# A change to a kernel

A Trainium2 kernel in Tile for eight cores. Each change is traced through the code before it is run; then its result is given, and at the end why.

## The inputs

From the reference program:

~~~python
kernel_name = 'mk_conv_seq_d2_conv_nchw64_80d3bd'
~~~

The reference program's inputs, by name, type and shape, before any split over the cores:

~~~text
x: bfloat16 [16, 64, 128, 128]
L0_conv_w1: bfloat16 [64, 64, 20, 20]
L1_conv_w1: bfloat16 [64, 64, 3, 3]
L1_conv_w2: bfloat16 [64, 64, 3, 3]
L1_conv_bn0_g: bfloat16 [64]
L1_conv_bn0_b: bfloat16 [64]
L1_conv_bn0_m: bfloat16 [64]
L1_conv_bn0_v: bfloat16 [64]
L1_conv_bn1_g: bfloat16 [64]
L1_conv_bn1_b: bfloat16 [64]
L1_conv_bn1_m: bfloat16 [64]
L1_conv_bn1_v: bfloat16 [64]
L1_conv_bn2_g: bfloat16 [64]
L1_conv_bn2_b: bfloat16 [64]
L1_conv_bn2_m: bfloat16 [64]
L1_conv_bn2_v: bfloat16 [64]
L1_conv_prelu1_a: bfloat16 [64]
L1_conv_prelu2_a: bfloat16 [64]
~~~

## The kernel

This version passes the check below. Lines that stand in the diff are not repeated here, as marked.

~~~python
from contextlib import ExitStack
import ml_dtypes
import numpy as np
from concourse import mybir
from concourse.bass import AP, Dst, RemoteDMATransfer
from concourse.libnrt import (
    PhysicalAddress,
    get_dma_mask_from_physical,
    logical_to_physical_core_id,
)
N = 128
K1 = 20
def _gauss_matrix(n):
    t = np.arange(-4, 5, dtype=np.float64)
    k = np.exp(-0.5 * t * t)
    k /= k.sum()
    g = np.zeros((n, n))
    for o in range(n):
        for i in range(9):
            g[o, min(max(o + i - 4, 0), n - 1)] += k[i]
    return g
def _tables():
    n = np.arange(N)
# ... lines 24 to 30 stand in the diff
        psi = b + 2 * np.pi * (k1 + k)[None, :] / N
# ... lines 32 to 44 stand in the diff
    c, s = np.cos(ang) @ g.T, np.sin(ang) @ g.T
    phi = (np.einsum('ab,cd->acbd', c[:K1], c[:K1]) - np.einsum('ab,cd->acbd', s[:K1], s[:K1])
           - np.einsum('ab,cd->acbd', s[1:], c[1:]) - np.einsum('ab,cd->acbd', c[1:], s[1:]))
    phi = phi.reshape(K1 * K1, N, N) / (N * N)
    return t1, r, phi, _gauss_matrix(16), _gauss_matrix(64)
G8 = [list(range(8))]
BF = mybir.dt.bfloat16
F32 = mybir.dt.float32
# ... lines 53 to 59 stand in the diff
    "L1_conv_bn1_g", "L1_conv_bn1_b", "L1_conv_bn1_m", "L1_conv_bn1_v",
    "L1_conv_bn2_g", "L1_conv_bn2_b", "L1_conv_bn2_m", "L1_conv_bn2_v",
    "L1_conv_prelu1_a", "L1_conv_prelu2_a",
]
def input_shard_spec():
    return {"x": (("core_a", "core_b", "hbm"), None, None, None)}
def _peer(arm, r):
    lg = arm.logical - arm.logical % 8 + r
    ph = logical_to_physical_core_id(lg, arm.node_id_4)
    pa = PhysicalAddress.from_phys(ph, node_id=arm.node_id_4)
    return pa, get_dma_mask_from_physical(int(arm) % 128, ph)
def _peer_mask_to(arm, r):
    lg = arm.logical - arm.logical % 8 + r
    return get_dma_mask_from_physical(logical_to_physical_core_id(lg, arm.node_id_4), int(arm) % 128)
def _a2a_masks(arm):
    reach = [_peer(arm, r)[1] for r in range(8)]
    free = list(range(16))
    out = [0] * 8
    for r in sorted(range(8), key=lambda r: bin(reach[r]).count("1")):
        pick = [e for e in free if reach[r] >> e & 1][:2]
        out[r] = sum(1 << e for e in pick)
        free = [e for e in free if e not in pick]
    return out
def kernel(tc, ins, outs):
    nc = tc.nc
    out = outs[0]
    x, w1 = ins["x"], ins["L0_conv_w1"]
# ... lines 87 to 118 stand in the diff
        wl = [keep.tile([128, 3, 2, 2, 64], BF, name=f"wl{i}") for i in range(2)]
        wc = [keep.tile([64, 64, 3, 3], BF, name=f"wc{i}") for i in range(2)]
        wr = [keep.tile([64, 3, 3, 64], BF, name=f"wr{i}") for i in range(2)]
        sc = keep.tile([128, 20], F32, name="sc")
# ... lines 123 to 170 stand in the diff
        nc.vector.tensor_mul(q3, s3, P3[:, :, 2])
        nc.vector.tensor_sub(t3, P3[:, :, 1], q3)
        s0, s1, s2 = (sc[:, i : i + 1] for i in range(3))
        t0, tb1, tb2 = (sc[:, i : i + 1] for i in range(3, 6))
        a1, a2 = P[:, 12:13], P[:, 13:14]
        gg = sc[:, 10:12]
        nc.vector.tensor_scalar(gg, P[:, 12:14], 1.0, None, ALU.is_le)
        nc.vector.tensor_scalar(gg, gg, 2.0, -1.0, ALU.mult, ALU.add)
        g1, g2 = sc[:, 10:11], sc[:, 11:12]
        s1g, t1g, s2g, t2g, xs, xo = (sc[:, i : i + 1] for i in range(12, 18))
        nc.vector.tensor_mul(s1g, s1, g1)
        nc.vector.tensor_mul(t1g, tb1, g1)
        nc.vector.tensor_mul(s2g, s2, g2)
        nc.vector.tensor_mul(t2g, tb2, g2)
# ... lines 185 to 408 stand in the diff
                            cc.wait_inc(credit, 2, block_collective=True)
# ... lines 410 to 417 stand in the diff
~~~

## The check

Each version is built for the chip and then run in the instruction-level simulator with its race detector on. The run must end, and the outputs must be finite and agree with the reference within bounds. A version can fail by a data race, a semaphore race, a deadlock, NaN or inf, wrong values, a read of memory that it has not written, or a refusal by the build. The simulator fills memory that was never written with NaN and refuses most reads of bytes that still belong to an earlier tile. Tile gives a tile its slot at its first write; tiles of one tag take their slots in the order in which the code first writes them, while other ready work may be reordered; a deadlock over slots is found when the kernel is built.

## Change 1, to the kernel above

~~~diff
--- before.py
+++ after.py
@@ -24,7 +24,9 @@
     k = np.arange(K1)
     a = 2 * np.pi * np.outer(n, k) / N
     t1 = np.concatenate([np.cos(a), np.sin(a)], 1)
-    r = np.zeros((N, K1, 2, 3, K1))
+    t1 = t1.reshape(64, 2, 40)
+    t1 = np.concatenate([t1, t1], 0)
+    r = np.zeros((N, K1, 2, 2, K1))
     b = 2 * np.pi * np.outer(n, k) / N
     neg = (-k) % K1
     for k1 in range(K1):
@@ -32,13 +34,11 @@
         R = [np.cos(b) - np.sin(psi), -np.sin(b) - np.cos(psi)]
         for cs in range(2):
             p, q = 0.5 * R[cs], 0.5 * R[cs][:, neg]
-            if k1 in (0, 10):
-                r[:, k1, cs, 1] = p + q
-                r[:, k1, cs, 2] = p - q
-            else:
-                r[:, k1, cs, 0] = p
-                r[:, k1, cs, 1] = q
-                r[:, k1, cs, 2] = -q
+            if k1 <= 10:
+                r[:, k1, cs] += p[:, None]
+            if k1 in (0, 10) or k1 > 10:
+                r[:, k1, cs, 0] += q
+                r[:, k1, cs, 1] -= q
     g = _gauss_matrix(N)
     kk = np.arange(K1 + 1)
     ang = 2 * np.pi * np.outer(kk, n) / N
@@ -53,7 +53,17 @@
 ET = mybir.EngineType
 ACTF = mybir.ActivationFunctionType
 ALU = mybir.AluOpType
-BASE = [(5 * j) >> 1 for j in range(8)]
+ST, UN = 26, 29
+def _modes():
+    cols = []
+    for j in range(8):
+        for u in range(ST if j < 7 else UN):
+            k = ST * j + u
+            a, b = divmod(k, K1)
+            na, nb = (-a) % K1, (-b) % K1
+            cols.append(k)
+            cols.append(-1 if na * K1 + nb == k or a == 0 else na * K1 + nb)
+    return cols + [-1, -1]
 NS = 3
 VECS = [
     "L1_conv_bn0_g", "L1_conv_bn0_b", "L1_conv_bn0_m", "L1_conv_bn0_v",
@@ -87,32 +97,37 @@
     def const(name, a):
         return nc.inline_tensor(np.ascontiguousarray(a, dtype=np.float32).astype(ml_dtypes.bfloat16), name=name)
     t1_np, r_np, phi_np, gb, gc = _tables()
-    cols = list(range(33)) + list(range(96, 128))
-    basis_np = phi_np[:, :, cols].reshape(4, 100, N, 65).transpose(1, 2, 0, 3)
+    basis_np = np.zeros((424, N, 66))
+    for i, m in enumerate(_modes()):
+        if m >= 0:
+            basis_np[i, :, 0:33] = phi_np[m][:, 0:33]
+            basis_np[i, :, 34:66] = phi_np[m][:, 96:128]
+    basis_np = basis_np.reshape(4, 106, N, 66).transpose(1, 2, 0, 3)
     bd_np = np.zeros((128, 128))
     bd_np[:64, :64] = gc.T
     bd_np[64:, 64:] = gc.T
-    gsel_np = np.zeros((128, 2, 4, 8))
+    gsel_np = np.zeros((4, 8, 2, 2, 2, 4, 2, 8))
     for q in range(4):
-        for b in range(16):
-            for par in range(2):
-                gsel_np[32 * q + b, par, q] = gb[par::2, b]
-    c_t1 = const("c_t1", t1_np)
-    c_rt = const("c_rt", r_np.reshape(128, 2400))
+        for s in range(2):
+            for b in range(16):
+                for par in range(2):
+                    gsel_np[q, b // 2, s, b % 2, par, q, s] = gb[par::2, b]
+    c_t1 = const("c_t1", t1_np.reshape(128, 80))
+    c_rt = const("c_rt", r_np.reshape(128, 1600))
     c_basis = const("c_basis", basis_np)
-    c_misc = const("c_misc", np.concatenate([np.eye(128), bd_np, gsel_np.reshape(128, 64)], 1))
+    c_misc = const("c_misc", np.concatenate([np.eye(128), bd_np, gsel_np.reshape(128, 128)], 1))
     es = ExitStack()
     with es:
         keep = es.enter_context(tc.sbuf_pool(name="keep", bufs=1))
         psum = es.enter_context(tc.psum_pool(name="psum", bufs=1))
         def pa_(tag="pa", bufs=4):
             return psum.tile([128, 512], F32, name="p_" + tag, tag=tag, bufs=bufs)
-        basis = keep.tile([100, N, 4, 65], BF, name="basis")
-        stg = [keep.tile([128, 8, 128], BF, name=f"stg{i}") for i in range(6)]
-        misc = keep.tile([128, 320], BF, name="misc")
+        basis = keep.tile([106, N, 4, 66], BF, name="basis")
+        stg = [keep.tile([128, 4 if i < 2 else 8, 128], BF, name=f"stg{i}") for i in range(7)]
+        misc = keep.tile([128, 384], BF, name="misc")
         ident, bdg = misc[:, 0:128], misc[:, 128:256]
-        gsel = misc[:, 256:320].rearrange("p (a n) -> p a n", a=2)
-        t1 = keep.tile([128, 40], BF, name="t1")
+        gsel = misc[:, 256:384].rearrange("p (a n) -> p a n", a=2)
+        t1 = keep.tile([128, 2, 40], BF, name="t1")
         V = keep.tile([14, 64], BF, name="V")
         V2 = keep.tile([14, 128], BF, name="V2")
         P = keep.tile([128, 14], F32, name="P")
@@ -123,48 +138,76 @@
         xc = keep.tile([128, 66], BF, name="xc")
         hc = keep.tile([128, 65], BF, name="hc")
         c2 = keep.tile([128, 64], BF, name="c2")
-        zt = keep.tile([100, 512], BF, name="zt")
+        zt = keep.tile([106, 512], BF, name="zt")
         tmps = [keep.tile([128, 4, 2, 35], F32, name=f"tmp{i}") for i in range(2)]
+        man = tc.manual_schedule()
+        man.__enter__()
         l0cm = tc.sbuf_pool(name="l0", bufs=1)
         l0 = l0cm.__enter__()
-        xt = l0.tile([128, 128, 128], BF, name="xt")
-        S1 = l0.tile([128, 128, 40], BF, name="S1")
-        rt = l0.tile([128, 20, 2, 60], BF, name="rt")
-        Wt = l0.tile([128, 64, 3, 20], BF, name="Wt")
-        Wn = l0.tile([128, 64, 3, 20], BF, name="Wn")
-        Xs = l0.tile([128, 8, 2, 60], BF, name="Xs")
-        X1 = l0.tile([128, 8, 2, 60], BF, name="X1")
-        Yb = l0.tile([128, 15, 64], BF, name="Yb")
-        Zs = l0.tile([128, 8, 60], BF, name="Zs")
-        Z2 = l0.tile([128, 400], BF, name="Z2")
-        zz = l0.tile([128, 512], BF, name="zz")
-        nc.scalar.dma_start(out=t1[:], in_=c_t1[:])
+        xt = l0.tile([128, 64, 2, 128], BF, name="xt")
+        S1 = l0.tile([128, 40, 128], BF, name="S1")
+        rt = l0.tile([128, 20, 2, 40], BF, name="rt")
+        Wt = l0.tile([128, 64, 49], BF, name="Wt")
+        Xs = l0.tile([128, 8, 2, 2, UN], BF, name="Xs")
+        X1 = l0.tile([128, 8, 2, 2, UN], BF, name="X1")
+        Yb = l0.tile([128, 8, 64], BF, name="Yb")
+        Zs = l0.tile([128, 8, 64], BF, name="Zs")
+        Z2 = l0.tile([128, 424], BF, name="Z2")
+        nc.scalar.dma_start(out=t1[:].rearrange("p a b -> p (a b)"), in_=c_t1[:])
         nc.scalar.dma_start(out=misc[:], in_=c_misc[:])
         for i, wname in enumerate(["L1_conv_w1", "L1_conv_w2"]):
             nc.scalar.dma_start(out=wc[i][:].rearrange("o i a b -> o (i a b)"), in_=ins[wname].rearrange("o i a b -> o (i a b)"))
         for i, v in enumerate(VECS):
-            nc.gpsimd.dma_start(out=V[i : i + 1, :], in_=ins[v].rearrange("(a c) -> a c", a=1))
-        xv = x.rearrange("b c h w -> h (b c) w")
-        for k in range(8):
-            nc.sync.dma_start(out=xt[:, 16 * k : 16 * k + 16, :], in_=xv[:, 16 * k : 16 * k + 16, :])
-        nc.sync.dma_start(out=rt[:].rearrange("p a b c -> p (a b c)"), in_=c_rt[:])
+            eng = nc.gpsimd if i < 9 else nc.scalar
+            eng.dma_start(out=V[i : i + 1, :], in_=ins[v].rearrange("(a c) -> a c", a=1))
+        xv = x.rearrange("b c (h p) w -> b h c (p w)", p=2)
+        chunks = [(b, 16 * k, 16) for k in range(3) for b in range(2)] + [(0, 48, 16), (1, 48, 8), (1, 56, 8)]
+        for n, (b, c0, cn) in enumerate(chunks):
+            nc.sync.dma_start(out=xt[64 * b : 64 * b + 64, c0 : c0 + cn].rearrange("p c a w -> p c (a w)"), in_=xv[b, :, c0 : c0 + cn, :])
+            if n == 5:
+                nc.sync.dma_start(out=rt[:].rearrange("p a b c -> p (a b c)"), in_=c_rt[:])
+        w1f = w1.rearrange("i o a b -> i o (a b)")
         for arm in tc.SwitchCoreId([ET.SP], 128):
-            b0 = BASE[arm.logical % 8]
-            wf = w1.rearrange("i o a b -> i o (a b)")
-            nc.sync.dma_start(out=Wt[0:64].rearrange("p o a b -> p o (a b)"), in_=wf[:, :, b0 * 20 : b0 * 20 + 60])
-            for t in range(3):
-                r = (20 - b0 - t) % 20
-                nc.sync.dma_start(out=Wn[64:128, :, t, :], in_=w1[:, :, r, :])
+            k0 = ST * (arm.logical % 8)
+            ex = [k - k0 for k in range(20, 220, 20) if 0 <= k - k0 < UN]
+            lo = min([20] + [28 - u for u in ex])
+            nc.sync.dma_start(out=Wt[0:64, :, 0:UN], in_=w1f[:, :, k0 : k0 + UN])
+            if k0 == 0:
+                nc.sync.dma_start(out=Wt[64:128, :, 28:48], in_=w1f[:, :, 0:20])
+                nc.sync.dma_start(out=Wt[64:128, :, 8:28], in_=w1f[:, :, 380:400])
+            else:
+                nc.sync.dma_start(out=Wt[64:128, :, lo:49], in_=w1f[:, :, 372 - k0 + lo : 421 - k0])
         for k in range(16):
             nc.sync.dma_start(out=basis[:, 8 * k : 8 * k + 8], in_=c_basis[:, 8 * k : 8 * k + 8])
+        s1n = [0]
+        def stage1(n):
+            b, c0, cn = chunks[n]
+            for h in range(0, cn, 8):
+                ps = pa_("pa")
+                for j in range(8):
+                    for p in range(2):
+                        nc.tensor.matmul(ps[:, 40 * j : 40 * j + 40], lhsT=xt[64 * b : 64 * b + 64, c0 + h + j, p, :], rhs=t1[64 * b : 64 * b + 64, p, :], start=p == 0, stop=p == 1)
+                bc = 64 * b + c0 + h
+                dst = S1[:, :, bc : bc + 8].rearrange("p k n -> p n k")
+                src = ps[:, 0:320].rearrange("p (n k) -> p n k", n=8)
+                (nc.scalar.copy if s1n[0] % 2 else nc.vector.tensor_copy)(dst, src)
+                s1n[0] += 1
+        eps = sc[:, 9:10]
+        nc.vector.memset(eps, 1e-5)
+        nc.vector.memset(Z2[:, 422:424], 0.0)
+        nc.vector.memset(xc[:], 0.0)
+        for i in range(2):
+            nc.gpsimd.memset(wl[i][:], 0.0)
+            nc.gpsimd.tensor_copy(wr[i][:], wc[i][:].rearrange("o i a b -> o b a i"))
+        for n in range(4):
+            stage1(n)
         pv = pa_("pb")
         nc.vector.tensor_copy(V2[:, 0:64], V[:])
         nc.vector.tensor_copy(V2[:, 64:128], V[:])
         nc.tensor.matmul(pv[:, 0:14], lhsT=V2[:], rhs=ident[0:14, 0:14], start=True, stop=True)
         nc.vector.tensor_copy(P[:], pv[:, 0:14])
         P3 = P[:, 0:12].rearrange("p (k f) -> p k f", k=3)
-        s3, t3, q3, eps = sc[:, 0:3], sc[:, 3:6], sc[:, 6:9], sc[:, 9:10]
-        nc.vector.memset(eps, 1e-5)
+        s3, t3, q3 = sc[:, 0:3], sc[:, 3:6], sc[:, 6:9]
         nc.scalar.activation(q3, P3[:, :, 3], ACTF.Sqrt, bias=eps)
         nc.vector.reciprocal(q3, q3)
         nc.vector.tensor_mul(s3, q3, P3[:, :, 0])
@@ -185,224 +228,242 @@
         nc.vector.tensor_mul(xs, s0, g2)
         nc.vector.tensor_mul(xo, s0, tb2)
         nc.vector.tensor_sub(xo, t0, xo)
+        nc.vector.tensor_scalar(xc[:, 1:65], xc[:, 1:65], t0, None, ALU.add)
         for i in range(2):
-            nc.gpsimd.memset(wl[i][:], 0.0)
-            nc.gpsimd.tensor_copy(wr[i][:], wc[i][:].rearrange("o i a b -> o b a i"))
-            wcv = wr[i][:]
+            pA, pB = pa_("pb"), pa_("pb")
+            idn = ident[0:64, 0:64]
             for kx in range(3):
-                pw = pa_("pb")
-                idn = ident[0:64, 0:64]
-                nc.tensor.matmul(pw[:, 0:64], lhsT=wcv[:, kx, 0:2, :].rearrange("p a i -> p (a i)"), rhs=idn, start=True, stop=True)
-                nc.tensor.matmul(pw[:, 64:128], lhsT=wcv[:, kx, 1:3, :].rearrange("p a i -> p (a i)"), rhs=idn, start=True, stop=True)
-                nc.tensor.matmul(pw[0:64, 128:192], lhsT=wcv[:, kx, 2, :], rhs=idn, start=True, stop=True)
-                nc.tensor.matmul(pw[64:128, 128:192], lhsT=wcv[:, kx, 0, :], rhs=idn, start=True, stop=True)
-                for dst, src, h in (
-                    (wl[i][:, kx, 0, 0, :], pw[:, 0:64], slice(0, 128)),
-                    (wl[i][:, kx, 1, 1, :], pw[:, 64:128], slice(0, 128)),
-                    (wl[i][0:64, kx, 1, 0, :], pw[0:64, 128:192], slice(0, 64)),
-                    (wl[i][64:128, kx, 0, 1, :], pw[64:128, 128:192], slice(64, 128)),
-                ):
-                    if i:
-                        nc.vector.tensor_scalar(dst, src, g1[h], None, ALU.mult)
-                    else:
-                        nc.vector.tensor_copy(dst, src)
-        nc.vector.memset(xc[:], 0.0)
-        nc.vector.tensor_scalar(xc[:, 1:65], xc[:, 1:65], t0, None, ALU.add)
+                wk = wr[i][:, kx]
+                c = slice(64 * kx, 64 * kx + 64)
+                d = slice(192 + 64 * kx, 256 + 64 * kx)
+                nc.tensor.matmul(pA[:, c], lhsT=wk[:, 0:2, :].rearrange("p a i -> p (a i)"), rhs=idn, start=True, stop=True)
+                nc.tensor.matmul(pA[:, d], lhsT=wk[:, 1:3, :].rearrange("p a i -> p (a i)"), rhs=idn, start=True, stop=True)
+                nc.tensor.matmul(pB[0:64, c], lhsT=wk[:, 2, :], rhs=idn, start=True, stop=True)
+                nc.tensor.matmul(pB[64:128, c], lhsT=wk[:, 0, :], rhs=idn, start=True, stop=True)
+            f, lo, hi = slice(0, 128), slice(0, 64), slice(64, 128)
+            for dst, src, h in (
+                (wl[i][:, :, 0, 0, :], pA[:, 0:192], f),
+                (wl[i][:, :, 1, 1, :], pA[:, 192:384], f),
+                (wl[i][lo, :, 1, 0, :], pB[lo, 0:192], lo),
+                (wl[i][hi, :, 0, 1, :], pB[hi, 0:192], hi),
+            ):
+                src = src.rearrange("p (k o) -> p k o", k=3)
+                if i:
+                    nc.vector.tensor_scalar(dst, src, g1[h], None, ALU.mult)
+                else:
+                    nc.vector.tensor_copy(dst, src)
+        def conv(ps, i, src):
+            for kx in range(3):
+                for sl in range(2):
+                    nc.tensor.matmul(ps, lhsT=wl[i][:, kx, sl].rearrange("p a o -> p (a o)"), rhs=src(kx, sl), start=kx + sl == 0, stop=kx + sl == 3)
+        stage1(4)
+        stage1(5)
         pc = pa_("pb")
-        for kx in range(3):
-            for sl in range(2):
-                nc.tensor.matmul(pc[:, 0:65], lhsT=wl[0][:, kx, sl].rearrange("p a o -> p (a o)"), rhs=xc[:, sl : sl + 65], start=kx + sl == 0, stop=kx + sl == 3)
+        conv(pc[:, 0:65], 0, lambda kx, sl: xc[:, sl : sl + 65])
         nc.scalar.activation(hc[:], pc[:, 0:65], ACTF.Identity, bias=t1g, scale=s1g)
         nc.vector.scalar_tensor_tensor(hc[:], hc[:], a1, hc[:], ALU.mult, ALU.max)
         nc.vector.memset(hc[0:64, 0:1], 0.0)
         nc.vector.memset(hc[64:128, 64:65], 0.0)
+        stage1(6)
         pc = pa_("pb")
-        for kx in range(3):
-            for sl in range(2):
-                nc.tensor.matmul(pc[:, 0:64], lhsT=wl[1][:, kx, sl].rearrange("p a o -> p (a o)"), rhs=hc[:, sl : sl + 64], start=kx + sl == 0, stop=kx + sl == 3)
+        conv(pc[:, 0:64], 1, lambda kx, sl: hc[:, sl : sl + 64])
         nc.scalar.activation(c2[:], pc[:, 0:64], ACTF.Identity, bias=t2g, scale=s2g)
         nc.vector.scalar_tensor_tensor(c2[:], c2[:], a2, c2[:], ALU.mult, ALU.max)
         nc.vector.tensor_scalar(c2[:], c2[:], g2, None, ALU.mult)
-        for i in range(6):
-            ts = 0 if i == 0 else 60 if i == 5 else 8
+        def prefill(i, eng):
+            n = 2 if i < 2 else 4
+            ts = 0 if i == 0 else 60 if i == 6 else 8
             for b in range(2):
                 for par in range(2):
-                    eng = nc.vector if (b + par) % 2 else nc.gpsimd
                     dst = stg[i][64 * b : 64 * b + 64].rearrange("p (t a) w -> p t a w", a=2)[:, :, par, 35:93]
-                    src = c2[64 * par : 64 * par + 64, ts : ts + 4].unsqueeze(2).to_broadcast([64, 4, 58])
+                    src = c2[64 * par : 64 * par + 64, ts : ts + n].unsqueeze(2).to_broadcast([64, n, 58])
                     eng.tensor_copy(dst, src)
-        for k in range(16):
-            ps = pa_("pa")
-            for j in range(8):
-                nc.tensor.matmul(ps[:, 40 * j : 40 * j + 40], lhsT=xt[:, 8 * k + j, :], rhs=t1[:], start=True, stop=True)
-            dst = S1[:, 8 * k : 8 * k + 8, :].rearrange("p a b -> p (a b)")
-            if k % 2:
-                nc.scalar.copy(dst, ps[:, 0:320])
-            else:
-                nc.vector.tensor_copy(dst, ps[:, 0:320])
-        pX = [pa_("pb"), pa_("pb")]
-        ops = []
-        for k1 in range(20):
-            kn = (20 - k1) % 20
+        for i in range(5):
+            prefill(i, nc.gpsimd)
+        stage1(7)
+        stage1(8)
+        pX = pa_("pb")
+        for n, k1 in enumerate(range(20)):
             for cs in range(2):
-                lhsT = S1[:, :, cs * 20 + k1]
-                if k1 not in (0, 10):
-                    ops.append((k1, lhsT, rt[:, k1, cs, 0:20].unsqueeze(1).to_broadcast([128, 2, 20])))
-                ops.append((kn, lhsT, rt[:, k1, cs, 20:60]))
-        seen = set()
-        last = {r // 10: n for n, (r, _, _) in enumerate(ops)}
-        for n, (r, lhsT, rhs) in enumerate(ops):
-            h = r // 10
-            nc.tensor.matmul(pX[h][:, 40 * (r % 10) : 40 * (r % 10) + 40], lhsT=lhsT, rhs=rhs, start=h not in seen, stop=last[h] == n, skip_group_check=True)
-            seen.add(h)
+                r = min(k1, 20 - k1)
+                dst = pX[:, 0:440].rearrange("p (e k) -> p e k", e=2)[:, :, 20 * r : 20 * r + 20]
+                nc.tensor.matmul(dst, lhsT=S1[:, 20 * cs + k1, :], rhs=rt[:, k1, cs, :], start=n + cs == 0, stop=n + cs == 20, skip_group_check=True)
         for h in range(2):
-            v = pX[h][:, 0:400].rearrange("p (g t e k) -> p g t e k", g=2, t=5, e=2)
-            for b in range(2):
-                for e in range(2):
-                    for o in range(2):
-                        dst = Xs[64 * e : 64 * e + 64, 4 * h + o : 4 * h + o + 3 : 2, b, :].rearrange("p g (t k) -> p g t k", t=3)
-                        src = v[64 * b : 64 * b + 64, :, 2 * o : 2 * o + 3, e, :]
-                        if e:
-                            nc.scalar.copy(dst, src)
-                        else:
-                            nc.vector.tensor_copy(dst, src)
-        for t in range(3):
-            nc.gpsimd.tensor_copy(Wt[64:128, :, t, 0:1], Wn[64:128, :, t, 0:1])
-            nc.gpsimd.tensor_copy(Wt[64:128, :, t, 1:20], Wn[64:128, :, t, 19:0:-1])
-        nc.vector.memset(zz[:], 0.0)
+            for s in range(2):
+                for b in range(2):
+                    dst = Xs[64 * h : 64 * h + 64, :, s, b, :]
+                    v = pX[64 * b : 64 * b + 64, 220 * (h ^ s) : 220 * (h ^ s) + 211]
+                    src = AP(v.tensor, v.offset, [v.ap[0], [ST, 8], [1, UN]])
+                    sg = -1.0 if (h, s) == (0, 1) else 1.0
+                    if b:
+                        nc.scalar.mul(dst, src, sg)
+                    else:
+                        nc.vector.tensor_scalar(dst, src, sg, None, ALU.mult)
         with tc.collective(replica_groups=G8, shared_outs=[X1[:]], sems=1) as cc:
             for arm in tc.SwitchCoreId([ET.Pool], 128):
                 me, ms = arm.logical % 8, _a2a_masks(arm)
                 tr = []
                 for r in range(8):
                     pa, _ = _peer(arm, r)
-                    src = Xs[:, r].rearrange("p b m -> p (b m)")
-                    tr.append(RemoteDMATransfer(dma_engine_mask=ms[r], src=src, dst=Dst(X1[:, me].rearrange("p b m -> p (b m)"), rid=pa.rid, pnc=pa.pnc, write_sem=cc.sems[0].sem)))
+                    src = Xs[:, r].rearrange("p s b m -> p (s b m)")
+                    tr.append(RemoteDMATransfer(dma_engine_mask=ms[r], src=src, dst=Dst(X1[:, me].rearrange("p s b m -> p (s b m)"), rid=pa.rid, pnc=pa.pnc, write_sem=cc.sems[0].sem)))
                 cc.remote_dma_fused(tr)
             cc.wait_inc(cc.sems[0], 16, acquire=[X1[:]])
+        for arm in tc.SwitchCoreId([ET.DVE], 128):
+            k0 = ST * (arm.logical % 8)
+            for u in range(UN):
+                if (k0 + u) % 20 == 0:
+                    nc.vector.tensor_copy(Wt[64:128, :, 48 - u : 49 - u], Wt[64:128, :, 28 - u : 29 - u])
+        prefill(5, nc.gpsimd)
+        prefill(6, nc.gpsimd)
         pY = [pa_("pa"), pa_("pa")]
-        for h in range(2):
-            nc.tensor.matmul(pY[h][:], lhsT=zz[:, 0:128], rhs=zz[:], start=True, stop=False, skip_group_check=True)
-        X1v = X1[:].rearrange("p r b m -> p (r b) m")
-        for m in range(60):
-            g, q, t, k = m // 4, m % 4, m // 20, m % 20
-            nc.tensor.matmul(pY[g // 8][32 * q : 32 * q + 16, 64 * (g % 8) : 64 * (g % 8) + 64], lhsT=X1v[:, :, m], rhs=Wt[:, :, t, k], start=False, stop=True, skip_group_check=True)
+        X1v = X1[:].rearrange("p r s b m -> p (r s b) m")
+        for u in range(UN):
+            g, q = u // 4, u % 4
+            for h in range(2):
+                nc.tensor.matmul(pY[h][32 * q : 32 * q + 32, 64 * g : 64 * g + 64], lhsT=X1v[64 * h : 64 * h + 64, :, u], rhs=Wt[64 * h : 64 * h + 64, :, 48 - u if h else u], start=True, stop=True)
+        Ya = l0.tile([128, 512], F32, name="Ya")
         Yf = Yb[:].rearrange("p g o -> p (g o)")
-        nc.vector.tensor_copy(Yf[:, 0:512], pY[0][:])
-        nc.scalar.copy(Yf[:, 512:960], pY[1][:, 0:448])
+        for p, lo, hi in ((128, 0, 256), (128, 256, 448), (32, 448, 512)):
+            nc.scalar.copy(Ya[0:p, lo:hi], pY[1][0:p, lo:hi])
+            nc.vector.tensor_add(Yf[0:p, lo:hi], Ya[0:p, lo:hi], pY[0][0:p, lo:hi])
         pZ = pa_("pb")
-        for g in range(15):
+        for g in range(8):
+            k, n = (128, 64) if g < 7 else (32, 16)
             for par in range(2):
-                nc.tensor.matmul(pZ[64 * par : 64 * par + 64, 32 * g : 32 * g + 32], lhsT=Yb[:, g, :], rhs=gsel[:, par, :], start=True, stop=True)
+                nc.tensor.matmul(pZ[64 * par : 64 * par + 64, 64 * g : 64 * g + n], lhsT=Yb[0:k, g, :], rhs=gsel[0:k, par, 0:n], start=True, stop=True)
         zsv = Zs[:].rearrange("p r m -> p m r")
-        pzv = pZ[:, 0:480].rearrange("p (m r) -> p m r", r=8)
-        nc.vector.tensor_copy(zsv[:, 0:30], pzv[:, 0:30])
-        nc.scalar.copy(zsv[:, 30:60], pzv[:, 30:60])
-        with tc.collective(replica_groups=G8, shared_outs=[Z2[:]], sems=1) as cc:
+        pzv = pZ[:, 0:464].rearrange("p (m r) -> p m r", r=8)
+        nc.vector.tensor_copy(zsv[:, 0:26], pzv[:, 0:26])
+        nc.scalar.copy(zsv[:, 26:58], pzv[:, 26:58])
+        with tc.collective(replica_groups=G8, shared_outs=[Z2[:, 0:422]], sems=1) as cc:
             for arm in tc.SwitchCoreId([ET.Pool], 128):
                 me, ms = arm.logical % 8, _a2a_masks(arm)
-                f = 20 * (me % 2)
+                n = 58 if me == 7 else 52
                 tr = []
                 for r in range(8):
                     pa, _ = _peer(arm, r)
-                    dst = Z2[:, BASE[me] * 20 + f : BASE[me] * 20 + 60]
-                    tr.append(RemoteDMATransfer(dma_engine_mask=ms[r], src=Zs[:, r, f:60], dst=Dst(dst, rid=pa.rid, pnc=pa.pnc, write_sem=cc.sems[0].sem)))
+                    dst = Z2[:, 52 * me : 52 * me + n]
+                    tr.append(RemoteDMATransfer(dma_engine_mask=ms[r], src=Zs[:, r, 0:n], dst=Dst(dst, rid=pa.rid, pnc=pa.pnc, write_sem=cc.sems[0].sem)))
                 cc.remote_dma_fused(tr)
-            cc.wait_inc(cc.sems[0], 16, acquire=[Z2[:]])
+            cc.wait_inc(cc.sems[0], 16, acquire=[Z2[:, 0:422]])
         pT = pa_("pb")
         for m in range(4):
-            nc.tensor.matmul(pT[0:100, 128 * m : 128 * m + 128], lhsT=Z2[:, 100 * m : 100 * m + 100], rhs=bdg, start=True, stop=True)
-        nc.vector.tensor_copy(zt[:, 0:256], pT[0:100, 0:256])
-        nc.scalar.copy(zt[:, 256:512], pT[0:100, 256:512])
+            nc.tensor.matmul(pT[0:106, 128 * m : 128 * m + 128], lhsT=Z2[:, 106 * m : 106 * m + 106], rhs=bdg, start=True, stop=True)
+        nc.vector.tensor_copy(zt[:, 0:256], pT[0:106, 0:256])
+        nc.scalar.copy(zt[:, 256:512], pT[0:106, 256:512])
         l0cm.__exit__(None, None, None)
         img = es.enter_context(tc.sbuf_pool(name="img", bufs=1, reuse_waits="tile"))
-        slots = [img.tile([128, 7, 1024], BF, name=f"slot{i}") for i in range(NS)]
         xr = [img.tile([128, 64, 74], BF, name=f"xr{i}") for i in range(2)]
         xb = [img.tile([128, 66, 2, 38], BF, name=f"xb{i}") for i in range(2)]
         hb = [img.tile([128, 65, 74], BF, name=f"hb{i}") for i in range(2)]
+        slots = [img.tile([128, 7, 1024], BF, name=f"slot{i}") for i in range(NS)]
         for b in range(2):
-            nc.gpsimd.memset(xr[b][:, :, 33:40], 0.0)
+            xb2 = xb[b][:].rearrange("p v k w -> p v (k w)")
+            nc.gpsimd.memset(xr[b][:, :, 33:39], 0.0)
             nc.gpsimd.memset(xr[b][:, :, 72:74], 0.0)
-            nc.vector.tensor_scalar(xr[b][:, :, 33:40], xr[b][:, :, 33:40], t2g, None, ALU.add)
-            nc.vector.memset(xb[b][:, 0:66:65], 0.0)
-            nc.vector.memset(xb[b][:, 1:65, 0, 0:1], 0.0)
-            nc.vector.memset(xb[b][:, 1:65, 1, 37:38], 0.0)
-            nc.vector.memset(xb[b][:, 1:65, 0, 37:38], 0.0)
-            nc.vector.memset(xb[b][:, 1:65, 1, 0:1], 0.0)
-            nc.vector.tensor_scalar(xb[b][:, 1:65, 0, 37:38], xb[b][:, 1:65, 0, 37:38], t0, None, ALU.add)
-            nc.vector.tensor_scalar(xb[b][:, 1:65, 1, 0:1], xb[b][:, 1:65, 1, 0:1], t0, None, ALU.add)
             nc.gpsimd.memset(hb[b][:, :, 0:74:73], 0.0)
-        def inverse(c):
-            r0 = 0 if c == 0 else 8 * c + 2
-            n = 10 if c == 0 else 6 if c == 15 else 8
-            pl, pr = pa_("pa"), pa_("pa")
-            for m in range(4):
-                nc.tensor.matmul(pl[:, 0 : n * 33], lhsT=zt[:, 128 * m : 128 * m + 128], rhs=basis[:, r0 : r0 + n, m, 0:33], start=m == 0, stop=m == 3)
-            for m in range(4):
-                nc.tensor.matmul(pr[:, 0 : n * 32], lhsT=zt[:, 128 * m : 128 * m + 128], rhs=basis[:, r0 : r0 + n, m, 33:65], start=m == 0, stop=m == 3)
+            nc.gpsimd.memset(xb2[:, 0:66:65], 0.0)
+            nc.gpsimd.memset(xb2[:, 1:65, 0:76:75], 0.0)
+            nc.gpsimd.memset(xb2[:, 1:65, 34:42], 0.0)
+            nc.vector.tensor_scalar(xr[b][:, :, 33:39], xr[b][:, :, 33:39], t2g, None, ALU.add)
+            nc.vector.tensor_scalar(xb2[:, 1:65, 34:42], xb2[:, 1:65, 34:42], t0, None, ALU.add)
+        def inverse(r0, n, first):
+            if n <= 6:
+                groups = [(0, n, pa_("pa"))]
+            else:
+                groups = [(0, 4, pa_("pa")), (4, n - 4, pa_("pa"))]
+            for d, k, p in groups:
+                for m in range(4):
+                    nc.tensor.matmul(p[:, 0 : k * 66], lhsT=zt[:, 128 * m : 128 * m + 128], rhs=basis[:, r0 + d : r0 + d + k, m, :], start=m == 0, stop=m == 3)
             tt, nt = r0 // 2, n // 2
-            for b in range(2):
-                for par in range(2):
-                    lo = xr[b][64 * par : 64 * par + 64, tt : tt + nt, 0:33]
-                    ro = xr[b][64 * par : 64 * par + 64, tt : tt + nt, 40:72]
-                    li = pl[64 * b : 64 * b + 64, 0 : n * 33].rearrange("p (t a w) -> p t a w", a=2, w=33)[:, :, par, :]
-                    ri = pr[64 * b : 64 * b + 64, 0 : n * 32].rearrange("p (t a w) -> p t a w", a=2, w=32)[:, :, par, :]
-                    h = slice(64 * par, 64 * par + 64)
-                    if par:
-                        nc.scalar.activation(lo, li, ACTF.Identity, bias=t2g[h], scale=g2[h])
-                    else:
-                        nc.vector.tensor_scalar(lo, li, g2[h], t2g[h], ALU.mult, ALU.add)
-                    nc.vector.tensor_scalar(ro, ri, g2[h], t2g[h], ALU.mult, ALU.add)
-                src = xr[b][:, tt : tt + nt, 0:72].rearrange("p t (k w) -> p t k w", k=2)
-                nc.vector.tensor_scalar(xb[b][:, 1 + tt : 1 + tt + nt, :, 1:37], src, xs, xo, ALU.mult, ALU.add)
-        def convs(s, st):
-            u0, n = (0, 5) if s == 0 else (4 * s + 1, 4)
+            for d, k, p in groups:
+                ta, tk = tt + d // 2, k // 2
+                for b in range(2):
+                    for par in range(2):
+                        h = slice(64 * par, 64 * par + 64)
+                        src = p[64 * b : 64 * b + 64, 0 : k * 66].rearrange("p (t a k w) -> p t a k w", a=2, k=2, w=33)[:, :, par]
+                        v = xr[b][h, ta, :]
+                        dst = AP(v.tensor, v.offset, [v.ap[0], [74, tk], [39, 2], [1, 33]])
+                        v = xb[b][h, 1 + ta, 0, :]
+                        dstb = AP(v.tensor, v.offset + 1, [v.ap[0], [76, tk], [41, 2], [1, 33]])
+                        if first:
+                            if par:
+                                nc.scalar.activation(dstb, src, ACTF.Identity, bias=t0[h], scale=s0[h])
+                            else:
+                                nc.vector.tensor_scalar(dstb, src, s0[h], t0[h], ALU.mult, ALU.add)
+                        elif par:
+                            nc.scalar.activation(dst, src, ACTF.Identity, bias=t2g[h], scale=g2[h])
+                        else:
+                            nc.vector.tensor_scalar(dst, src, g2[h], t2g[h], ALU.mult, ALU.add)
+            if first:
+                for d, k, p in groups:
+                    for b in range(2):
+                        for par in range(2):
+                            h = slice(64 * par, 64 * par + 64)
+                            src = p[64 * b : 64 * b + 64, 0 : k * 66].rearrange("p (t a k w) -> p t a k w", a=2, k=2, w=33)[:, :, par]
+                            v = xr[b][h, tt + d // 2, :]
+                            dst = AP(v.tensor, v.offset, [v.ap[0], [74, k // 2], [39, 2], [1, 33]])
+                            if par:
+                                nc.scalar.activation(dst, src, ACTF.Identity, bias=t2g[h], scale=g2[h])
+                            else:
+                                nc.vector.tensor_scalar(dst, src, g2[h], t2g[h], ALU.mult, ALU.add)
+            else:
+                for b in range(2):
+                    src = xr[b][:, tt : tt + nt, 0:72].rearrange("p t (k w) -> p t k w", k=2)
+                    nc.vector.tensor_scalar(xb[b][:, 1 + tt : 1 + tt + nt, :, 1:37], src, xs, xo, ALU.mult, ALU.add)
+        def convs(r0, rows, st):
+            t, nt = r0 // 2, rows // 2
+            u0, n = (0, nt + 1) if r0 == 0 else (t + 1, nt)
             for b in range(2):
                 p1 = pa_("pb")
-                for kx in range(3):
-                    for sl in range(2):
-                        nc.tensor.matmul(p1[:, 0 : n * 72], lhsT=wl[0][:, kx, sl].rearrange("p a o -> p (a o)"), rhs=xb[b][:, u0 + sl : u0 + sl + n, :, kx : kx + 36], start=kx + sl == 0, stop=kx + sl == 3)
+                conv(p1[:, 0 : n * 72], 0, lambda kx, sl: xb[b][:, u0 + sl : u0 + sl + n, :, kx : kx + 36])
                 hv = hb[b][:, u0 : u0 + n, 1:73]
                 nc.scalar.activation(hv, p1[:, 0 : n * 72].rearrange("p (t w) -> p t w", w=72), ACTF.Identity, bias=t1g, scale=s1g)
                 nc.vector.scalar_tensor_tensor(hv, hv, a1, hv, ALU.mult, ALU.max)
-                if s == 0:
+                if r0 == 0:
                     nc.vector.memset(hb[b][0:64, 0:1, :], 0.0)
-                if s == 15:
+                if r0 + rows == N:
                     nc.vector.memset(hb[b][64:128, 64:65, :], 0.0)
             for b in range(2):
                 p2 = pa_("pb")
-                for kx in range(3):
-                    for sl in range(2):
-                        rhs = hb[b][:, 4 * s + sl : 4 * s + sl + 4, :].rearrange("p t (k w) -> p t k w", k=2)[:, :, :, kx : kx + 35]
-                        nc.tensor.matmul(p2[:, 0:280], lhsT=wl[1][:, kx, sl].rearrange("p a o -> p (a o)"), rhs=rhs, start=kx + sl == 0, stop=kx + sl == 3)
-                tmp = tmps[b]
-                skip = xr[b][:, 4 * s : 4 * s + 4, :].rearrange("p t (k w) -> p t k w", k=2)[:, :, :, 0:35]
-                nc.vector.scalar_tensor_tensor(tmp[:], p2[:, 0:280].rearrange("p (t k w) -> p t k w", t=4, k=2), s2g, skip, ALU.mult, ALU.add)
-                nc.vector.scalar_tensor_tensor(tmp[:], tmp[:], a2, tmp[:], ALU.mult, ALU.max)
+                conv(p2[:, 0 : nt * 70], 1, lambda kx, sl: hb[b][:, t + sl : t + sl + nt, :].rearrange("p t (k w) -> p t k w", k=2)[:, :, :, kx : kx + 35])
+                tmp = tmps[b][:, 0:nt]
+                skip = xr[b][:, t : t + nt, :].rearrange("p t (k w) -> p t k w", k=2)[:, :, :, 0:35]
+                nc.vector.scalar_tensor_tensor(tmp, p2[:, 0 : nt * 70].rearrange("p (t k w) -> p t k w", t=nt, k=2), s2g, skip, ALU.mult, ALU.add)
+                nc.vector.scalar_tensor_tensor(tmp, tmp, a2, tmp, ALU.mult, ALU.max)
                 for par in range(2):
                     d = st[64 * b : 64 * b + 64, par, :]
-                    dst = AP(d.tensor, d.offset, [d.ap[0], [256, 4], [93, 2], [1, 35]])
+                    dst = AP(d.tensor, d.offset, [d.ap[0], [256, nt], [93, 2], [1, 35]])
                     h = slice(64 * par, 64 * par + 64)
                     nc.scalar.activation(dst, tmp[h], ACTF.Identity, scale=g2[h])
-        ov = out.rearrange("(k b) c (s t) w -> b s k c (t w)", t=8, b=2)
-        ovc = out.rearrange("(k b) c (s t) w -> b s c k (t w)", t=8, b=2)
+        steps = [(0, 4), (4, 4)] + [(8 * s, 8) for s in range(1, 16)]
+        def need(s):
+            done = 0 if s == 0 else steps[s][0] + 2
+            return done, min(N, steps[s][0] + steps[s][1] + 2) - done
+        inverse(*need(0), True)
+        convs(*steps[0], stg[0])
+        man.__exit__(None, None, None)
+        ov = out.rearrange("(k b) c h w -> b c k (h w)", b=2)
         with tc.collective(replica_groups=G8, shared_outs=[g[:] for g in slots], sems=2 * NS) as cc:
-            inverse(0)
-            for s in range(16):
-                st = stg[0 if s == 0 else 5 if s == 15 else 1 + (s - 1) % 4]
-                convs(s, st)
-                if s < 15:
-                    inverse(s + 1)
+            for s, (r0, rows) in enumerate(steps):
+                st = stg[s if s < 2 else 6 if s == 16 else 2 + (s - 2) % 4]
+                if s:
+                    convs(r0, rows, st)
+                if s < 16:
+                    inverse(*need(s + 1), False)
                 g = slots[s % NS]
                 data, credit = cc.sems[s % NS], cc.sems[NS + s % NS]
                 stf = st[:].rearrange("p a b -> p (a b)")
+                c = slice(128 * r0, 128 * (r0 + rows))
+                e = 128 * rows
                 for arm in tc.SwitchCoreId([ET.Pool, ET.SP], 128):
                     me = arm.logical % 8
                     if me:
                         pa, mask = _peer(arm, 0)
                         if s >= NS:
                             cc.wait_inc(credit, 2, acquire=[g[:]], block_collective=True)
-                        cc.remote_dma(g[:, me - 1, :], stf, remote_sem=data, pid=pa.pnc, routing_id=pa.rid, dma_engine_mask=mask)
+                        cc.remote_dma(g[:, me - 1, 0:e], stf, remote_sem=data, pid=pa.pnc, routing_id=pa.rid, dma_engine_mask=mask)
                     else:
                         if s >= NS:
                             cc.remote_sem_update_broadcast(credit, release=[g[:]])
@@ -410,8 +471,8 @@
                         if s == 0:
                             cc.wait_entry_barrier(synchronizes=[g[:]])
                         for b in range(2):
-                            nc.sync.dma_start(out=ov[b, s, 0], in_=stf[64 * b : 64 * b + 64])
+                            nc.sync.dma_start(out=ov[b, :, 0, c], in_=stf[64 * b : 64 * b + 64])
                         total = sum(bin(_peer_mask_to(arm, r)).count("1") for r in range(1, 8))
                         cc.wait_inc(data, total, acquire=[g[:]])
                         for b in range(2):
-                            nc.sync.dma_start(out=ovc[b, s, :, 1:8], in_=g[64 * b : 64 * b + 64])
+                            nc.sync.dma_start(out=ov[b, :, 1:8, c], in_=g[64 * b : 64 * b + 64, :, 0:e])
~~~

### Trace

1. Hunks in order.
 - `_tables`: `t1` becomes [128, 2, 40]; `r` becomes [N, 20, 2, 2, 20].
 - `BASE` gives way to `ST, UN = 26, 29` and `_modes()`.
 - Constants: basis 4×106 modes by 66 columns; `gsel` 128 columns.
 - Tiles: seven `stg`, `zt` on 106 partitions, new `l0` shapes, `tc.manual_schedule()`.
 - Loads: `xt` in nine chunks, some `V` rows on `nc.scalar`, `Wt` of 49 columns; `Wn` and `zz` go.
 - `stage1`, `pA`/`pB`, `conv`, `prefill`, a single `pX`, signed `Xs`, DVE fix-up copies, `pY` halves with `Ya`, `Z2` of 424.
 - `img` pool reordered; `inverse` and `convs` take row ranges; 17 steps, the first ahead of the last collective.

2. Stage 1. The nine chunks cover image 0 as 0,16,32,48 (16 each) and image 1 as 0,16,32 (16), 48, 56 (8). `stage1` is called for 0-3, 4, 5, 6, 7 and 8, so all of `S1` is written. `t1.reshape(64, 2, 40)` puts row 2h+p at [h, p], as `(h p)` does for `xt`; the second copy serves image 1. Each 40-column group is `start=p == 0, stop=p == 1`. A later `start` clears the bank's bits, but earlier groups are already complete. One `ps` uses one row half, so two row tiles never share a live bank.

3. `pX`. k1=0 writes r=0, k1=10 writes r=10, k1=19 writes r=1. `n + cs == 0` and `n + cs == 20` hold once each. Does a non-start first write pick up old data? The Trainium skill's page on PSUM says the first `first_mm` clears the whole bank's bits over the written quadrants, and later matmuls overwrite where a bit is clear. All 220 columns per e are written and 440 fit in 512.
 Values: old rows 0..10 got p from k1 and ±q from 20-k1. The new table keeps p for k1≤10 and ±q for k1>10 or 0, 10. Equal.

4. `Xs`. The raw pattern `[[ST, 8], [1, UN]]` reaches 7·26+28 = 210, inside the 211 taken. With Z(k) = e0·W(k) + e1·W(-k), and e0 even and e1 odd, Z(-k) = -e1·W(k) + e0·W(-k). `h ^ s` and the sign at (0, 1) give exactly this. All [8, 2, 2, 29] are written on both halves.

5. `Wt`. Lower half: largest k0 is 182, 182+29 = 211 of 400. Upper half: column 48-u should hold 420-k when b is nonzero; the load puts flat 372-k0+idx at idx, giving 420-k0-u. For k0=26 the end is 395, in range. For b=0 the mode is 400-k, at idx 28-u, and the DVE arm copies it to 48-u. `lo` takes the least 28-u, so the source is loaded.
 Core 0: u=1 reads idx 47 = flat 19; u=21 reads idx 27 = 399; u=20 copies idx 8 = 380 into 28; u=0 copies idx 28 into 48 earlier in the same queue, before 28 is overwritten. It reads flat 0, which is right. Middle core k0=104: u=16 (k=120), idx 12 = flat 280, lo=12. Last core k0=182: u=18 (k=200), idx 10 = flat 200, and lo=10.

6. `pY`. Lower and upper K halves write `pY[0]` and `pY[1]`. Is this the different-row-tiles hazard? The PSUM page forbids two row tiles in one bank; here each row half has its own tile. M=32 fills a whole quadrant, so removing `zz` leaves no unwritten row that is read. u=28 gives g=7, q=0; the last evacuation and the last `pZ` matmul both use 32 partitions. `tensor_add` takes one SBUF and one PSUM input, which is legal for VectorE.

7. `gsel`, `Zs`, `Z2`. Partition 32q+4r+2s+b matches `(r s b)`. Output column 64g+16q+8s+r' is 8(2u+s)+r', so `pzv` has m=2u+s, 58 in all, 464 columns. Core 7 sends 58 at 364, ending at 422; others 52. Columns 422:424 are zeroed by the vector memset. `_modes()` has 364+58+2 = 424 entries in the same order. Self-paired or a=0 modes get -1 and a zero basis row, and their data are finite. Each core receives eight sends over two engines, 16.

8. Constant path. `pA` columns 0:192 and 192:384, `pB` halves: the same slices as before, batched by kx; `wl` is zeroed first. `prefill` runs wholly on GpSimd, including copies from partition 64 to 0. Is that legal? The GPSIMD page speaks of Pool instructions that read partitions another core wrote in the previous one, so reads across cores occur; the source `c2` comes from VectorE, with Tile's semaphore between. For offset operands as such the Trainium skill does not say. `stg[0]`, `[1]` have two row pairs, others four; s=16 takes `stg[6]`, s=2..15 rotate over 2..5.

9. Slots. `pa` and `pb` hold four each, eight banks. In program order, every tile's last reader precedes the write four tiles later. GpSimd's order is `wl`, `wr`, prefill 0-4, send, wait, prefill 5-6, send, wait, memsets; nothing earlier waits on something later in that list. No cycle. The contents of `manual_schedule` are not printed.

10. Inverse ranges. need(0) = (0, 6), need(1) = (6, 4), need(2) = (10, 8), need(16) = (122, 6). Six rows make 396 columns; eight split 4+4. `convs` s=0 reads `xb` rows 0..3, pairs 0..2 present; s=2 reads rows 5..9, pairs 4..8, just completed; s=16 reads 61..65, with row 65 zeroed.
 `xr` writes 0..32 and 39..71, column 39 from the zero basis column, hence `t2g`; 33..38 are preset. In `xb`, offset+1 with step 41 hits 1..33 and 42..74; 34..41 hold `t0`, 0 and 75 zero. `xs·xr+xo` equals s0·v+t0, so first and later paths agree.

11. Memory reuse. `xr`, `xb`, `hb` take 58248 bytes; `l0` ends at 61136 unpadded, so `slots` overlap `Z2` and `Ya`. Could a peer write core 0's slot while `Z2` is read? The slots are `shared_outs` of a collective opened after these reads, with its entry barrier; Tile's release dependencies cover the local part. Roughly 194 KB total is well under 208 KiB.

12. Output. `ov[b, :, 1:8, c]` is [64, 7, e], matching `g[..., 0:e]`; s=0,1 send 512 columns, others 1024. The slot s%3 and credit protocol are unchanged; one extra step on both sides adds matching waits.

13. Forecast: no fault found. The riskiest new access is the reversed `Wt` read at 48-u, closed by the DVE copy from 28-u and by `lo`. Remaining doubt lies in the collectives and SwitchCoreId inside `manual_schedule`, and in the offset GpSimd copies. A pass is expected.

Verdict before the run: it passes the check (chance of passing: 73 in 100).

### Result

The version passed the check.

## Why change 1 passed

A near version read memory that it had not written, or went out of bounds:

~~~text
concourse.bass_interp.WorkerFailure: Worker process crashed during simulation: 1 (exit code 1), 2 (exit code 1), 3 (exit code 1), 4 (exit code 1), 5 (exit code 1), 6 (exit code 1), 7 (exit code 1), 8 (exit code 1)
Worker 1 raised RuntimeError: Attempt to read data for sbuf tensor xb0_1463 (id: 44) accessed memory that's potentially conflicting with
- xt_131 (line 147, id: 32)
(The other workers' errors are in this exception's `raised`, and on stderr.)
~~~

From that version to this one:

~~~diff
--- before.py
+++ after.py
@@ -366,7 +366,7 @@
             nc.gpsimd.memset(xb2[:, 0:66:65], 0.0)
             nc.gpsimd.memset(xb2[:, 1:65, 0:76:75], 0.0)
-            nc.gpsimd.memset(xb2[:, 1:65, 34:40], 0.0)
+            nc.gpsimd.memset(xb2[:, 1:65, 34:42], 0.0)
             nc.vector.tensor_scalar(xr[b][:, :, 33:39], xr[b][:, :, 33:39], t2g, None, ALU.add)
-            nc.vector.tensor_scalar(xb2[:, 1:65, 34:40], xb2[:, 1:65, 34:40], t0, None, ALU.add)
+            nc.vector.tensor_scalar(xb2[:, 1:65, 34:42], xb2[:, 1:65, 34:42], t0, None, ALU.add)
         def inverse(r0, n, first):
             if n <= 6:
~~~

The weakest place is the seam between the two column halves of `xb`. Each row is 2 × 38 = 76 columns. With `first` true, `inverse` writes 33 columns from offset 1 and 33 more at step 41, that is 1..33 and 42..74. The eight columns 34..41 come from no matmul. Here `nc.gpsimd.memset(xb2[:, 1:65, 34:42], 0.0)` and the following add of `t0` write exactly those.

The near version stopped at 40, so columns 40 and 41 had no writer in rows 1..3. The later path repairs this for its own rows: `xb[b][:, 1 + tt : 1 + tt + nt, :, 1:37]` covers 1..36 and 39..74, including 40 and 41. But `convs(*steps[0], stg[0])` reads rows 0..3 with `kx : kx + 36` in both halves, so it meets the gap.

The message reports a read of `xb0` over bytes of `xt`. By the unpadded sizes, `xb[0]` starts at byte 18944 in the order of the `tile()` calls, or at 19092 in the order of the first writes; either way it ends within the first 32768 bytes, which `xt` held. The message does not name the instruction; by the code, the first `conv` on `xb[0]` is the first to read columns 40 and 41. The deciding rule, from the stated check and this message, is that unwritten bytes still belong to the earlier tile. The kernel before change 1 used the `1:37` write for every row, plus memsets at both halves' edges, so it had no such gap.

The trace in hindsight. The forecast was right. Step 10 decided it: "step 41 hits 1..33 and 42..74; 34..41 hold `t0`" is the count that the near version breaks, though step 13 named the `Wt` read as the riskiest access instead.

Step 9 is false in "send, wait, prefill 5-6, send, wait" as a GpSimd order: neither `cc.wait_inc` there has `block_collective=True`, so each executes nothing. The no-cycle finding stands.

Step 5 is too broad in "column 48-u should hold 420-k when b is nonzero": for k = 1..19, where a = 0, the partner is 20-k. Its own count for core 0 (u=1, flat 19) uses the right value, so its finding stands.

Step 9 also left the inside of `manual_schedule` open, and step 8 the offset GpSimd copies. The pass settles both for the build and the simulator; on a chip they were not run.

To carry over. When a tile in reused memory gets a second write path with a different column split, list the columns that path writes and check that the constant fill covers exactly the rest that the first reader touches.
